# Graph network step with edge sorting, edge attention, message passing, MLP

A Trainium2 kernel in raw Bass, and a series of changes to it. Each change is traced through the code, then its result is given.

The kernel runs as a series of blocks, each with its own semaphores apart from the six in `w["dma"]`, which blocks share for gpsimd DMAs: two on-chip sorts of the edge list, dense passes over 98 blocks of 512 nodes, and passes over 50 groups of 512 edges. In most blocks the sync engine loads, gpsimd stores or issues indirect gathers and scatters and in some also computes, and the tensor, vector and scalar engines compute. In the passes `pipelined` gives every engine its list of stages with lags, as an unrolled prologue, a `Fori` loop and an unrolled tail. Stages of different engines are ordered by one semaphore per product, read through `done`, and slot reuse by `done` with an offset or by DMA completion counts such as `stored` and `scattered`. When a block closes, `new_block` resets the gpsimd DMA queue and clears the block's semaphores.

## The inputs

The reference program's inputs, by name, type and shape:

~~~text
x: float32 [50000, 128]
src: int32 [25000]
dst: int32 [25000]
edge_attr_128: float32 [25000, 128]
edge_weight: float32 [25000]
L0_gnn_lin_w: float32 [128, 128]
L0_gnn_att_src: float32 [1, 8, 16]
L0_gnn_att_dst: float32 [1, 8, 16]
L0_gnn_gat_bias: float32 [128]
L0_gnn_proj_w: float32 [128, 128]
L0_gnn_proj_b: float32 [128]
L0_gnn_ln_gamma: float32 [128]
L0_gnn_ln_beta: float32 [128]
L1_gnn_globals_g: float32 [1, 128]
L1_gnn_W_e_k: float32 [128, 128]
L1_gnn_W_e_b: float32 [128]
L1_gnn_eps: float32 [1, 1]
L1_gnn_W1: float32 [256, 512]
L1_gnn_b1: float32 [512]
L1_gnn_W2: float32 [512, 128]
L1_gnn_b2: float32 [128]
L2_gnn_factors: float32 [50000, 128]
L2_gnn_Wm: float32 [256, 128]
L2_gnn_bm: float32 [128]
L2_gnn_Wc: float32 [256, 128]
L2_gnn_bc: float32 [128]
L3_gnn_weight: float32 [128, 128]
L3_gnn_bias: float32 [1, 128]
L3_gnn_ln_gamma: float32 [128]
L3_gnn_ln_beta: float32 [128]
~~~

## The kernel

This version passes the check below. Parts that the changes do not touch are left out, as marked.

~~~python
import concourse.bass as bass
from concourse import mybir
from contextlib import ExitStack
F32, I32, BF16 = mybir.dt.float32, mybir.dt.int32, mybir.dt.bfloat16
ALU = mybir.AluOpType
ACT = mybir.ActivationFunctionType
P = 128
D = 128
N, E = 50000, 25000
HEADS, HD = 8, 16
HID = 512
SLOTS = 4
BLK = P * SLOTS
NBLK = 98
NPAD = NBLK * BLK
TILES = 196
EPAD = TILES * P
GROUPS = 50
SROWS = (GROUPS + 2) * BLK + 16
PAD_ROWS = SROWS - EPAD
AW = D + 2 * HEADS
XW = D + 2
LO = 256
LN_EPS = 1e-5
SKIP = 1.0e6
LOWEST = -3.0e38
class Tally:
    def __init__(self, eng, sem, per):
        self.eng, self.sem, self.per = eng, sem, per
    def begin(self, turn):
        self.base, self.n = turn * self.per, 0
    def inc(self, instruction):
        self.n += 1
        instruction.then_inc(self.sem, 1)
    def wait(self):
        self.eng.wait_ge(self.sem, self.base + self.n)
    def end(self):
        assert self.n == self.per, f"per must be {self.n}"
def tables(nc):
    def dram(name, rows, cols):
        return nc.dram_tensor(name, (rows, cols), F32).ap()
    return {
        "att": dram("t_att", NPAD, AW), "gat": dram("t_gat", NPAD, D),
        "x1": dram("t_x1", NPAD, XW), "x2": dram("t_x2", NPAD, XW), "x3": dram("t_x3", NPAD, XW),
        "sum_dst": dram("t_sum_dst", NPAD, D), "sum_src": dram("t_sum_src", NPAD, D),
        "by_dst": dram("t_by_dst", SROWS, 4), "by_src": dram("t_by_src", SROWS, 4),
    }
def blocks4(table, row):
    return table[bass.ds(row, BLK), :].rearrange("(p j) d -> p j d", p=P)
def new_block(nc, ctx, sems):
    def zero():
        with nc.Block() as after:
            @after.gpsimd
            def _(pool):
                pool.dma_reset()
                for s in sems:
                    pool.sem_clear(s)
    ctx.callback(zero)
    return ctx.enter_context(nc.Block())
def prepare(nc, a, w):
    with ExitStack() as c:
        loaded, folded, vec, step = (c.enter_context(nc.semaphore(n)) for n in
                                     ("w_loaded", "w_folded", "w_vec", "w_step"))
        ps = c.enter_context(nc.psum_tensor("w_ps", [P, 4, 512], F32))
        att = c.enter_context(nc.sbuf_tensor("w_att", [P, 2], F32))
        attm = c.enter_context(nc.sbuf_tensor("w_attm", [P, 2 * HEADS], F32))
        linw = c.enter_context(nc.sbuf_tensor("w_linw", [P, D], F32))
        gatb = c.enter_context(nc.sbuf_tensor("w_gatb", [P, D], F32))
        projb = c.enter_context(nc.sbuf_tensor("w_projb", [P, D], F32))
        w1b = c.enter_context(nc.sbuf_tensor("w_w1b", [P, HID], F32))
        glob = c.enter_context(nc.sbuf_tensor("w_glob", [P, 1], F32))
        b1 = c.enter_context(nc.sbuf_tensor("w_b1", [P, 4], F32))
        block = new_block(nc, c, [loaded, folded, vec, step])
        loads = [(w["ident"][:, :], a["ident"]), (w["hmask"][:, :], a["hmask"]), (w["expand"][:, :], a["expand"]),
                 (w["wl"][:, 0:D], a["linwT"]), (w["proj"][:, :], a["projT"]), (linw[:, :], a["linw"]),
# ... lines 76 to 82 left out
                 (w["w3"][:, :], a["w3"]), (w["b3"][:, :], a["b3"]), (w["g3"][:, :], a["g3"]), (w["be3"][:, :], a["be3"])]
        @block.sync
        def _(sp):
            for dst, src in loads:
                sp.dma_start(dst, src).then_inc(loaded, 16)
        @block.vector
        def _(dve):
            nc.vector.memset(w["eps"][:, :], LN_EPS)
            dve.wait_ge(loaded, 16 * len(loads))
            for k in range(2):
                nc.vector.tensor_scalar(attm[:, k * HEADS:(k + 1) * HEADS], w["hmask"][:, :], att[:, k:k + 1], None,
                                        ALU.mult).then_inc(vec, 1)
            nc.vector.tensor_scalar(w["eps1"][:, :], w["eps1"][:, :], 1.0, None, ALU.add).then_inc(step, 1)
            dve.wait_ge(folded, 1)
            nc.vector.tensor_copy(w["wl"][:, D:AW], ps[:, 0, 0:2 * HEADS])
            nc.vector.tensor_tensor(w["c0"][:, :], ps[:, 1, 0:D], projb[:, :], ALU.add)
            nc.vector.tensor_tensor(w["b1"][:, :], ps[:, 2, 0:4], b1[:, :], ALU.add).then_inc(step, 1)
            dve.wait_ge(step, 2)
        @block.tensor
        def _(pe):
            pe.wait_ge(loaded, 16 * len(loads))
            pe.wait_ge(vec, 2)
            nc.tensor.matmul(ps[:, 0, 0:2 * HEADS], linw[:, :], attm[:, :], start=True, stop=True)
            nc.tensor.matmul(ps[:, 1, 0:D], gatb[:, :], w["proj"][:, :], start=True, stop=True)
            for k in range(4):
                last = nc.tensor.matmul(ps[:, 2, k:k + 1], w1b[:, k * D:(k + 1) * D], glob[:, :], start=True, stop=True)
            last.then_inc(folded, 1)
def sort_edges(nc, a, w, t, which):
    col, row = a[which + "_col"], a[which + "_row"]
    out = t["by_dst" if which == "dst" else "by_src"]
    STEPS = TILES // SLOTS
    with ExitStack() as c:
        def sb(name, shape, dt=F32):
            return c.enter_context(nc.sbuf_tensor(f"s{which}_{name}", shape, dt))
        sems = []
        def sem(name):
            sems.append(c.enter_context(nc.semaphore(f"s{which}_{name}")))
# ... lines 120 to 133 left out
        cnt_ps = c.enter_context(nc.psum_tensor(f"s{which}_cnt", [P, 2, LO], F32))
        look_ps = c.enter_context(nc.psum_tensor(f"s{which}_look", [P, 2, 512], F32))
        base_ps = c.enter_context(nc.psum_tensor(f"s{which}_base", [P, 512], F32))
# ... lines 137 to 144 left out
        def _(sp):
            for dst, src in ((srcc[:, :], a["src_col"]), (dstc[:, :], a["dst_col"]), (rec[:, :, 2:4], a["rec_col"]),
                             (iota[:, :], a["iota"]), (iotap[:, :], a["iotap"]), (tri[:, :, :], a["tri"])):
                sp.dma_start(dst, src).then_inc(loaded, 16)
            sp.dma_start(out[EPAD:SROWS, :], a["sentinel"]).then_inc(loaded, 16)
            sp.sem_inc(rows_free, 1)
            with sp.Fori(0, STEPS) as i:
                sp.wait_ge(rows_free, i + 1)
                sp.dma_start(krow[:, :], row[:, bass.ds(i * BLK, BLK)].to_broadcast([P, BLK])).then_inc(rows_in, 16)
            sp.wait_ge(loaded, 16 * 7)
        @block.gpsimd
        def _(pool):
            limit = pool.to_reg(SROWS - 1)
            def scatter(g, u):
                pool.wait_ge(p4_ready, g + 1)
                pool.sem_inc(gate, 1)
                for j in range(SLOTS):
                    nc.gpsimd.indirect_dma_start(out, bass.IndirectOffsetOnAxis(ap=pos4[:, u, j:j + 1], axis=0),
                                                 rec4[:, u, j, :], None, bounds_check=limit,
                                                 oob_is_err=False).then_inc(sent[u], 16)
            with pool.Fori(0, STEPS // 2) as i:
                for u in range(2):
                    scatter(2 * i + u, u)
            scatter(STEPS - 1, 0)
            pool.wait_ge(sent[0], 16 * SLOTS * (STEPS - STEPS // 2))
            pool.wait_ge(sent[1], 16 * SLOTS * (STEPS // 2))
# ... lines 171 to 245 left out
        def _(act):
            with act.Fori(0, TILES, 2) as i:
                for u in range(2):
                    act.wait_ge(updated, SLOTS + i + u)
                    act.wait_ge(seeded, 1)
                    act.wait_ge(looked, SLOTS + i + u - 1)
                    nc.scalar.activation(count[:, u, :, :], cnt_ps[:, :, :], ACT.Copy).then_inc(copied, 1)
        @block.tensor
        def _(pe):
# ... lines 255 to 275 left out
            with pe.Fori(0, STEPS) as i:
                pe.wait_ge(hot_t, i + 1)
                for j in range(SLOTS):
                    pe.wait_ge(copied, i * SLOTS + j + 1)
                    pe.wait_ge(picked, i * SLOTS + j + 1)
                    for k in range(2):
                        last = nc.tensor.matmul(look_ps[:, j % 2, 0:LO], oh_t[:, k, j * P:(j + 1) * P],
                                                count[:, j % 2, k, :], start=(k == 0), stop=(k == 1))
                    last.then_inc(looked, 1)
                    pe.wait_ge(hots, TILES + i * SLOTS + j + 1)
                    count_tile(j).then_inc(updated, 1)
AHEAD = 4
def done(eng, sem, g, before=0):
    eng.wait_ge(sem, g + (AHEAD + 1 - before))
def pipelined(eng, stages, count, unroll):
    longest = max(lag for _, lag in stages)
    turns = (count - longest) // unroll
    def step(tau, i):
        for stage, lag in stages:
            at = tau - lag
            if i is None:
                if 0 <= at < count:
                    stage(at, at // unroll, at % unroll)
            else:
                stage(i * unroll + at, i + at // unroll, at % unroll)
    for tau in range(longest):
        step(tau, None)
    with eng.Fori(0, turns) as i:
        for u in range(unroll):
            step(longest + u, i)
    for tau in range(longest + turns * unroll, count + longest):
        step(tau, None)
class Phase:
    def __init__(self, nc, ctx, name):
        self.nc, self.ctx, self.name, self.steps, self.all = nc, ctx, name, [], []
        self.gate = self.sem("gate")
    def sb(self, name, shape, dt=F32):
        return self.ctx.enter_context(self.nc.sbuf_tensor(f"{self.name}_{name}", shape, dt))
    def ps(self, name, shape):
        return self.ctx.enter_context(self.nc.psum_tensor(f"{self.name}_{name}", shape, F32))
    def sem(self, name):
        self.all.append(self.ctx.enter_context(self.nc.semaphore(f"{self.name}_{name}")))
        return self.all[-1]
# ... lines 319 to 322 left out
    def sems(self, name, n):
        return [self.sem(f"{name}{k}") for k in range(n)]
    def step(self, *names):
        made = [self.sem(n) for n in names]
        self.steps += made
        return made
    def apart(self, eng):
        eng.sem_inc(self.gate, 1)
    def start(self, eng):
        for s in self.steps:
            eng.sem_inc(s, AHEAD)
def transposes4(nc, out, src, ident):
    for j in range(SLOTS):
        last = nc.tensor.transpose(out[:, j * P:(j + 1) * P], src[:, j, 0:D], ident[:, :])
    return last
def stats4(ph, tally, src, st, mv):
# ... lines 339 to 342 left out
    tally.wait()
    ph.apart(tally.eng)
    for j in range(SLOTS):
        last = nc.vector.bn_aggr(mv[:, j, :], st[:, j, :])
# ... lines 347 to 351 left out
def attention_inputs(nc, a, w, t):
    with ExitStack() as c:
# ... lines 354 to 357 left out
        psT, psO = ph.ps("psT", [P, 2, BLK]), ph.ps("psO", [P, 2, SLOTS, LO])
        loaded, stored = ph.sems("loaded", 2), ph.dma(w, 2)
        s_stat, s_sd, s_rs, s_h, s_tr, s_hT, s_mm, s_o = ph.step("stat", "sd", "rs", "h", "tr", "hT", "mm", "o")
        ch1, ch2 = ph.sems("ch", 2)
        block = new_block(nc, c, ph.all)
        @block.sync
        def _(sp):
            ph.start(sp)
            def load(g, q, b):
                done(sp, s_h, g, 2)
                sp.dma_start(x[:, b], blocks4(a["x"], g * BLK)).then_inc(loaded[b], 16)
            pipelined(sp, [(load, 0)], NBLK, 2)
        @block.gpsimd
        def _(pool):
            def store(g, q, b):
                done(pool, s_o, g)
                pool.dma_start(blocks4(t["att"], g * BLK), o[:, b]).then_inc(stored[b], 16)
                pool.dma_start(blocks4(t["gat"], g * BLK), o[:, b, :, 0:D]).then_inc(stored[b], 16)
            pipelined(pool, [(store, 0)], NBLK, 2)
            for b in range(2):
                pool.wait_ge(stored[b], 16 * NBLK)
        @block.vector
        def _(dve):
# ... lines 381 to 389 left out
                done(dve, s_sd, g)
                done(dve, s_h, g, 2)
                c2.begin(g)
                c2.inc(nc.vector.reciprocal(rs[:, b, :], sd[:, b, :]))
                c2.wait()
                nc.vector.scalar_tensor_tensor(nm[:, b, :], mv[:, b, :, 0], -1.0, rs[:, b, :], ALU.mult, ALU.mult).then_inc(s_rs, 1)
                c2.end()
            def evacuate(g, q, b):
                done(dve, s_mm, g)
                dve.wait_ge(stored[b], q * 32)
                nc.vector.tensor_copy(o[:, b], psO[:, b, :, 0:AW]).then_inc(s_o, 1)
            pipelined(dve, [(scale, 1), (stats, 0), (evacuate, 2)], NBLK, 2)
        @block.scalar
        def _(act):
            def deviation(g, q, b):
                done(act, s_stat, g)
                done(act, s_rs, g, 2)
                nc.scalar.activation(sd[:, b, :], mv[:, b, :, 1], ACT.Sqrt, bias=w["eps"][:, :]).then_inc(s_sd, 1)
            def relu(g, q, b):
                done(act, s_rs, g)
                done(act, s_tr, g, 2)
                normalise4(nc, h[:, b], x[:, b], lambda j: rs[:, b, j:j + 1], lambda j: nm[:, b, j:j + 1], ACT.Relu).then_inc(s_h, 1)
            def evacuate(g, q, b):
                done(act, s_tr, g)
                done(act, s_mm, g, 2)
                nc.scalar.activation(hT[:, b], psT[:, b], ACT.Copy).then_inc(s_hT, 1)
            pipelined(act, [(deviation, 0), (relu, 1), (evacuate, 2)], NBLK, 2)
        @block.tensor
        def _(pe):
            def turn(g, q, b):
                done(pe, s_h, g)
                done(pe, s_hT, g, 2)
                transposes4(nc, psT[:, b], h[:, b], w["ident"]).then_inc(s_tr, 1)
            def project(g, q, b):
                done(pe, s_hT, g)
                done(pe, s_o, g, 2)
                for j in range(SLOTS):
                    last = nc.tensor.matmul(psO[:, b, j, 0:AW], hT[:, b, j * P:(j + 1) * P], w["wl"][:, :], start=True, stop=True)
                last.then_inc(s_mm, 1)
            pipelined(pe, [(turn, 0), (project, 1)], NBLK, 2)
def attention_outputs(nc, a, w, t):
    with ExitStack() as c:
# ... lines 432 to 436 left out
        psT, psO = ph.ps("psT", [P, 2, BLK]), ph.ps("psO", [P, 2, BLK])
        loaded, stored = ph.sems("loaded", 2), ph.dma(w, 2)
        s_xb, s_tr, s_gT, s_mm, s_st1, s_sd1, s_rs1, s_y, s_st2, s_sd2, s_xo = ph.step(
            "xb", "tr", "gT", "mm", "st1", "sd1", "rs1", "y", "st2", "sd2", "xo")
        ch1, ch2, ch3, ch4 = ph.sems("ch", 4)
        block = new_block(nc, c, ph.all)
        @block.sync
        def _(sp):
            ph.start(sp)
            def load(g, q, b):
                done(sp, s_xb, g, 2)
                done(sp, s_tr, g, 2)
                sp.dma_start(ga[:, b], blocks4(t["gat"], g * BLK)).then_inc(loaded[b], 16)
                sp.dma_start(x[:, b], blocks4(a["x"], g * BLK)).then_inc(loaded[b], 16)
            pipelined(sp, [(load, 0)], NBLK, 2)
        @block.gpsimd
        def _(pool):
            def shift(g, q, b):
                pool.wait_ge(loaded[b], q * 32 + 32)
                done(pool, s_st2, g, 2)
                nc.gpsimd.tensor_tensor(xb[:, b], x[:, b], w["be0"][:, :].unsqueeze(1).to_broadcast([P, SLOTS, D]), ALU.add).then_inc(s_xb, 1)
            def store(g, q, b):
                done(pool, s_xo, g)
                pool.dma_start(blocks4(t["x1"], g * BLK), xo[:, b]).then_inc(stored[b], 16)
            pipelined(pool, [(shift, 0), (store, 2)], NBLK, 2)
            for b in range(2):
                pool.wait_ge(stored[b], 16 * (NBLK // 2))
        @block.vector
        def _(dve):
# ... lines 466 to 477 left out
                done(dve, s_sd1, g)
                c2.begin(g)
                c2.inc(nc.vector.reciprocal(rs[:, b, :], sd[:, 0, b, :]))
                c2.wait()
                nc.vector.scalar_tensor_tensor(nm[:, b, :], mv[:, 0, b, :, 0], -1.0, rs[:, b, :], ALU.mult, ALU.mult).then_inc(s_rs1, 1)
                c2.end()
            def second(g, q, b):
                done(dve, s_y, g)
                done(dve, s_xb, g)
                dve.wait_ge(stored[b], q * 16)
                c3.begin(g)
                c3.inc(nc.vector.tensor_tensor(y[:, b], y[:, b], w["g0"][:, :].unsqueeze(1).to_broadcast([P, SLOTS, D]), ALU.mult))
                c3.wait()
                c3.inc(nc.vector.tensor_tensor(xo[:, b, :, 0:D], y[:, b], xb[:, b], ALU.add))
                c3.wait()
                stats4(ph, c3, xo[:, b], st[:, 1, b], mv[:, 1, b]).then_inc(s_st2, 1)
                c3.end()
            def finish(g, q, b):
                done(dve, s_sd2, g)
# ... lines 497 to 504 left out
            def evacuate(g, q, b):
                done(act, s_tr, g)
                done(act, s_mm, g, 2)
                nc.scalar.activation(gT[:, b], psT[:, b], ACT.Copy).then_inc(s_gT, 1)
# ... lines 509 to 520 left out
        def _(pe):
            def turn(g, q, b):
                pe.wait_ge(loaded[b], q * 32 + 32)
                done(pe, s_gT, g, 2)
                transposes4(nc, psT[:, b], ga[:, b], w["ident"]).then_inc(s_tr, 1)
            def project(g, q, b):
                done(pe, s_gT, g)
                done(pe, s_st1, g, 2)
                for j in range(SLOTS):
                    last = nc.tensor.matmul(psO[:, b, j * P:(j + 1) * P], gT[:, b, j * P:(j + 1) * P], w["proj"][:, :], start=True, stop=True)
                last.then_inc(s_mm, 1)
            pipelined(pe, [(turn, 0), (project, 1)], NBLK, 2)
def mlp(nc, a, w, t):
    with ExitStack() as c:
# ... lines 535 to 538 left out
        psT, psH, psO = ph.ps("psT", [P, 2, BLK]), ph.ps("psH", [P, 4, BLK]), ph.ps("psO", [P, 2, BLK])
        loaded, stored = ph.sems("loaded", 2), ph.dma(w, 2)
        s_xb, s_h, s_hh, s_tr, s_hT, s_up, s_ra, s_rv, s_mm, s_st, s_sd, s_xo = ph.step(
            "xb", "h", "hh", "tr", "hT", "up", "ra", "rv", "mm", "st", "sd", "xo")
        up2 = ph.sem("up2")
        ch1, ch2 = ph.sems("ch", 2)
        block = new_block(nc, c, ph.all)
        @block.sync
        def _(sp):
            ph.start(sp)
            def load(g, q, b):
                done(sp, s_xb, g, 2)
                done(sp, s_h, g, 2)
                done(sp, s_hh, g, 2)
                sp.dma_start(x[:, b], blocks4(t["x1"], g * BLK)).then_inc(loaded[b], 16)
                sp.dma_start(ag[:, b], blocks4(t["sum_dst"], g * BLK)).then_inc(loaded[b], 16)
            pipelined(sp, [(load, 0)], NBLK, 2)
        @block.gpsimd
        def _(pool):
            def shift(g, q, b):
                pool.wait_ge(loaded[b], q * 32 + 32)
                done(pool, s_st, g, 2)
                nc.gpsimd.tensor_tensor(xb[:, b], x[:, b, :, 0:D], w["b2"][:, :].unsqueeze(1).to_broadcast([P, SLOTS, D]), ALU.add).then_inc(s_xb, 1)
            def store(g, q, b):
                done(pool, s_xo, g)
                pool.dma_start(blocks4(t["x2"], g * BLK), xo[:, b]).then_inc(stored[b], 16)
            pipelined(pool, [(shift, 0), (store, 2)], NBLK, 2)
            for b in range(2):
                pool.wait_ge(stored[b], 16 * (NBLK // 2))
        @block.vector
        def _(dve):
# ... lines 570 to 574 left out
            def evacuate(g, q, b):
                done(dve, s_tr, g)
                done(dve, s_up, g, 2)
                nc.vector.tensor_copy(hT[:, b], psT[:, b]).then_inc(s_hT, 1)
            def relu(g, q, b):
                done(dve, s_up, g)
                done(dve, s_mm, g, 2)
                for k in (2, 3):
                    last = nc.vector.tensor_scalar(r[:, b, k], psH[:, k], w["b1"][:, k:k + 1], 0.0, ALU.add, ALU.max)
                last.then_inc(s_rv, 1)
            def add(g, q, b):
                done(dve, s_mm, g)
                done(dve, s_xb, g)
                done(dve, s_sd, g, 2)
                dve.wait_ge(stored[b], q * 16)
                c1.begin(g)
                c1.inc(nc.vector.tensor_tensor(xo[:, b, :, 0:D], psO[:, b].rearrange("p (j d) -> p j d", j=SLOTS), xb[:, b], ALU.add))
                c1.wait()
                stats4(ph, c1, xo[:, b], st[:, b], mv[:, b]).then_inc(s_st, 1)
                c1.end()
            def finish(g, q, b):
                done(dve, s_sd, g)
                c2.begin(g)
                c2.inc(nc.vector.reciprocal(xo[:, b, :, D:D + 1], sd[:, b, :].unsqueeze(2)))
# ... lines 599 to 645 left out
def factor_update(nc, a, w, t):
    with ExitStack() as c:
# ... lines 648 to 651 left out
        psT, psA, psO = ph.ps("psT", [P, 2, BLK]), ph.ps("psA", [P, 2, BLK]), ph.ps("psO", [P, 2, BLK])
        loaded, stored = ph.sems("loaded", 2), ph.dma(w, 2)
        s_h, s_xh, s_ta, s_th, s_aT, s_hT, s_mm, s_st, s_sd, s_xo = ph.step("h", "xh", "ta", "th", "aT", "hT", "mm", "st", "sd", "xo")
        ch1, ch2 = ph.sems("ch", 2)
        block = new_block(nc, c, ph.all)
        @block.sync
        def _(sp):
            ph.start(sp)
            def load(g, q, b):
                done(sp, s_xh, g, 2)
                done(sp, s_ta, g, 2)
                sp.dma_start(ag[:, b], blocks4(t["sum_src"], g * BLK)).then_inc(loaded[b], 16)
                sp.dma_start(x[:, b], blocks4(t["x2"], g * BLK)).then_inc(loaded[b], 16)
            pipelined(sp, [(load, 0)], NBLK, 2)
        @block.gpsimd
        def _(pool):
            def add(g, q, b):
                done(pool, s_h, g)
                done(pool, s_st, g, 2)
                nc.gpsimd.tensor_tensor(xh[:, b], x[:, b, :, 0:D], h[:, b], ALU.add).then_inc(s_xh, 1)
            def store(g, q, b):
                done(pool, s_xo, g)
                pool.dma_start(blocks4(t["x3"], g * BLK), xo[:, b]).then_inc(stored[b], 16)
            pipelined(pool, [(add, 0), (store, 2)], NBLK, 2)
            for b in range(2):
                pool.wait_ge(stored[b], 16 * (NBLK // 2))
        @block.vector
        def _(dve):
            c1, c2 = Tally(dve, ch1, 3), Tally(dve, ch2, 1)
            def evacuate(g, q, b):
                done(dve, s_ta, g)
                done(dve, s_mm, g, 2)
                nc.vector.tensor_copy(aT[:, b], psA[:, b]).then_inc(s_aT, 1)
            def add(g, q, b):
                done(dve, s_mm, g)
                done(dve, s_xh, g)
                done(dve, s_sd, g, 2)
                dve.wait_ge(stored[b], q * 16)
                c1.begin(g)
                c1.inc(nc.vector.tensor_tensor(o[:, b], psO[:, b].rearrange("p (j d) -> p j d", j=SLOTS),
                                        w["bc"][:, :].unsqueeze(1).to_broadcast([P, SLOTS, D]), ALU.add))
                c1.wait()
                c1.inc(nc.vector.scalar_tensor_tensor(xo[:, b, :, 0:D], o[:, b], 0.0, xh[:, b], ALU.max, ALU.add))
                c1.wait()
                stats4(ph, c1, xo[:, b], st[:, b], mv[:, b]).then_inc(s_st, 1)
                c1.end()
            def finish(g, q, b):
# ... lines 699 to 712 left out
            def evacuate(g, q, b):
                done(act, s_th, g)
                done(act, s_mm, g, 2)
                nc.scalar.activation(hT[:, b], psT[:, b], ACT.Copy).then_inc(s_hT, 1)
# ... lines 717 to 739 left out
def graph_output(nc, a, w, t, out):
    with ExitStack() as c:
# ... lines 742 to 747 left out
        psT, psO = ph.ps("psT", [P, 2, BLK]), ph.ps("psO", [P, 2, BLK])
        loaded, stored = ph.sems("loaded", 2), ph.dma(w, 2)
        s_xb, s_tr, s_aT, s_mm, s_z, s_zm, s_e, s_st, s_ve, s_rs, s_nm, s_y, s_xo = ph.step(
            "xb", "tr", "aT", "mm", "z", "zm", "e", "st", "ve", "rs", "nm", "y", "xo")
# ... lines 752 to 755 left out
        def _(sp):
            ph.start(sp)
            def load(g, q, b):
                done(sp, s_xb, g, 2)
                done(sp, s_tr, g, 2)
                sp.dma_start(ag[:, b], blocks4(t["sum_src"], g * BLK)).then_inc(loaded[b], 16)
                sp.dma_start(x[:, b], blocks4(t["x3"], g * BLK)[:, :, 0:D]).then_inc(loaded[b], 16)
            pipelined(sp, [(load, 0)], NBLK, 2)
        @block.gpsimd
        def _(pool):
            nc.gpsimd.memset(half[:, :], -0.5).then_inc(s_half, 1)
            pool.wait_ge(s_half, 1)
            def clip(g, q, b):
                done(pool, s_z, g)
                done(pool, s_e, g, 2)
                ph.apart(pool)
                nc.gpsimd.tensor_scalar(zm[:, b], z[:, b], 0.0, None, ALU.min).then_inc(s_zm, 1)
            def shift(g, q, b):
                pool.wait_ge(loaded[b], q * 32 + 32)
                done(pool, s_xo, g, 2)
                nc.gpsimd.tensor_tensor(xb[:, b], x[:, b], w["be3"][:, :].unsqueeze(1).to_broadcast([P, SLOTS, D]), ALU.add).then_inc(s_xb, 1)
            def power(g, q, b):
                done(pool, s_st, g)
                done(pool, s_rs, g, 2)
                ph.apart(pool)
                nc.gpsimd.tensor_scalar(ve[:, b, :], mv[:, b, :, 1], LN_EPS, None, ALU.add).then_inc(s_ve, 1)
                done(pool, s_ve, g)
                done(pool, s_nm, g, 2)
                done(pool, s_y, g, 2)
                nc.gpsimd.tensor_tensor(rs[:, b, :], ve[:, b, :], half[:, :], ALU.pow).then_inc(s_rs, 1)
            def store(g, q, b):
                done(pool, s_xo, g)
                pool.dma_start(blocks4(out, g * BLK), xo[:, b]).then_inc(stored[b], 16)
            pipelined(pool, [(clip, 0), (shift, 0), (power, 1), (store, 3)], NBLK, 2)
            for b in range(2):
                pool.wait_ge(stored[b], 16 * (NBLK // 2))
        @block.vector
        def _(dve):
# ... lines 794 to 807 left out
                c1.wait()
                stats4(ph, c1, u[:, b], st[:, b], mv[:, b]).then_inc(s_st, 1)
                c1.end()
            def scale(g, q, b):
                done(dve, s_rs, g)
                nc.vector.scalar_tensor_tensor(nm[:, b, :], mv[:, b, :, 0], -1.0, rs[:, b, :], ALU.mult, ALU.mult).then_inc(s_nm, 1)
            def add(g, q, b):
                done(dve, s_y, g)
                done(dve, s_xb, g)
                dve.wait_ge(stored[b], q * 16)
                c2.begin(g)
                c2.inc(nc.vector.tensor_tensor(y[:, b], y[:, b], w["g3"][:, :].unsqueeze(1).to_broadcast([P, SLOTS, D]), ALU.mult))
                c2.wait()
                nc.vector.tensor_tensor(xo[:, b], y[:, b], xb[:, b], ALU.add).then_inc(s_xo, 1)
                c2.end()
            pipelined(dve, [(scale, 2), (elu, 1), (bias, 0), (add, 2)], NBLK, 2)
        @block.scalar
        def _(act):
            def evacuate(g, q, b):
                done(act, s_tr, g)
                done(act, s_mm, g, 2)
                nc.scalar.activation(aT[:, b], psT[:, b], ACT.Copy).then_inc(s_aT, 1)
# ... lines 830 to 841 left out
        def _(pe):
            def turn(g, q, b):
                pe.wait_ge(loaded[b], q * 32 + 32)
                done(pe, s_aT, g, 2)
                transposes4(nc, psT[:, b], ag[:, b], w["ident"]).then_inc(s_tr, 1)
            def project(g, q, b):
                done(pe, s_aT, g)
                done(pe, s_z, g, 2)
                for j in range(SLOTS):
                    last = nc.tensor.matmul(psO[:, b, j * P:(j + 1) * P], aT[:, b, j * P:(j + 1) * P], w["w3"][:, :], start=True, stop=True)
                last.then_inc(s_mm, 1)
            pipelined(pe, [(turn, 0), (project, 1)], NBLK, 2)
def clear_sums(nc, t):
    with ExitStack() as c:
        zero = c.enter_context(nc.sbuf_tensor("z_zero", [P, 8 * D], F32))
        ready, cleared = c.enter_context(nc.semaphore("z_ready")), c.enter_context(nc.semaphore("z_cleared"))
        block = new_block(nc, c, [ready, cleared])
        @block.vector
        def _(dve):
            nc.vector.memset(zero[:, :], 0.0).then_inc(ready, 1)
        @block.sync
        def _(sp):
            sp.wait_ge(ready, 1)
            with sp.Fori(0, NPAD // (8 * P)) as i:
                for table in (t["sum_dst"], t["sum_src"]):
                    sp.dma_start(table[bass.ds(i * 8 * P, 8 * P), :].rearrange("(p j) d -> p (j d)", p=P),
                                 zero[:, :]).then_inc(cleared, 16)
            sp.wait_ge(cleared, 2 * 16 * (NPAD // (8 * P)))
class Edges(Phase):
    def __init__(self, nc, ctx, w, name, table, key, first, second, widths):
# ... lines 872 to 879 left out
        self.psK, self.psB = self.ps("psK", [P, BLK]), self.ps("psB", [P, BLK])
        self.loaded, self.gathered, self.scattered = self.sems("loaded", 4), self.dma(w, 2), self.dma(w, 4)
        self.own, self.init = self.sem("own"), self.sem("init")
        self.s_idx, self.s_k, self.s_kr, self.s_flag, self.s_msg, self.s_scan, self.s_back, self.s_rows = self.step(
            "idx", "k", "kr", "flag", "msg", "scan", "back", "rows")
    def load(self, sp, users):
        def stage(g, q, m):
            for s in users:
                done(sp, s, g, 4)
            sp.dma_start(self.rec[:, m], self.table[bass.ds(g * BLK, BLK), :].rearrange("(j p) f -> p j f", p=P)).then_inc(self.loaded[m], 16)
            sp.dma_start(self.nxt[:, m], self.table[bass.ds(g * BLK + 1, BLK), self.key:self.key + 1].rearrange("(j p) f -> p (j f)", p=P),
                         allow_slow_non_contiguous=True).then_inc(self.loaded[m], 16)
        return stage
    def indices(self, dve):
        nc, tally = self.nc, Tally(dve, self.own, 1)
        def stage(g, q, m):
            dve.wait_ge(self.loaded[m], q * 32 + 32)
            dve.wait_ge(self.scattered[m], q * 16 * SLOTS)
            done(dve, self.s_idx, g, 1)
            tally.begin(g)
            for k, field in enumerate(self.fields):
                if field is not None:
                    nc.vector.tensor_copy(self.index[:, m, k], self.rec[:, m, :, field])
            tally.inc(nc.vector.tensor_tensor(self.same[:, m], self.nxt[:, m], self.rec[:, m, :, self.key], ALU.is_equal))
            tally.wait()
            nc.vector.scalar_tensor_tensor(self.index[:, m, 2], self.same[:, m], SKIP, self.rec[:, m, :, self.key],
                                           ALU.mult, ALU.add).then_inc(self.s_idx, 1)
            tally.end()
        return stage
    def flags(self, dve):
        def stage(g, q, m):
            b = m % 2
            done(dve, self.s_kr, g)
            done(dve, self.s_scan, g, 2)
            self.nc.vector.tensor_tensor(self.flag[:, b], self.kr[:, b, 1:BLK + 1], self.kr[:, b, 0:BLK], ALU.is_equal).then_inc(self.s_flag, 1)
        return stage
    def clear(self, dve):
        self.nc.vector.memset(self.kr[:, 1, BLK:BLK + 1], -1.0)
        self.nc.vector.memset(self.sums[:, 1, BLK - 1:BLK], 0.0).then_inc(self.init, 1)
        dve.wait_ge(self.init, 1)
    def evacuate(self, dve):
        def stage(g, q, m):
            b = m % 2
            done(dve, self.s_back, g)
            dve.wait_ge(self.scattered[(m + 2) % 4], (q + m // 2) * 16 * SLOTS)
            self.nc.vector.tensor_copy(self.rows[:, b], self.psB[:, :].rearrange("p (j d) -> p j d", j=SLOTS)).then_inc(self.s_rows, 1)
        return stage
    def run_pool(self, pool, tables, target, users):
        nc = self.nc
        limits = [pool.to_reg(x.shape[0] - 1) for x in tables]
        last = pool.to_reg(NPAD - 1)
        def gather(g, q, m):
            b = m % 2
            done(pool, self.s_idx, g)
            for s in users:
                done(pool, s, g, 2)
            self.apart(pool)
            for k, x in enumerate(tables):
                for j in range(SLOTS):
                    nc.gpsimd.indirect_dma_start(self.got[k][:, b, j, :], None, x,
                                                 bass.IndirectOffsetOnAxis(ap=self.index[:, m, k, j:j + 1], axis=0),
                                                 bounds_check=limits[k], oob_is_err=True).then_inc(self.gathered[b], 16)
        def scatter(g, q, m):
            done(pool, self.s_rows, g)
            self.apart(pool)
            for j in range(SLOTS):
                nc.gpsimd.indirect_dma_start(target, bass.IndirectOffsetOnAxis(ap=self.index[:, m, 2, j:j + 1], axis=0),
                                             self.rows[:, m % 2, j, :], None, bounds_check=last, oob_is_err=False
                                             ).then_inc(self.scattered[m], 16)
        pipelined(pool, [(gather, 0), (scatter, 2)], GROUPS, 4)
        for b in range(2):
            pool.wait_ge(self.gathered[b], 16 * SLOTS * len(tables) * (GROUPS // 2))
        for m in range(4):
            pool.wait_ge(self.scattered[m], 16 * SLOTS * ((GROUPS + 3 - m) // 4))
    def arrived(self, eng, q, m, tables):
        eng.wait_ge(self.gathered[m % 2], (2 * q + m // 2 + 1) * 16 * SLOTS * tables)
    def key_rows(self, pe):
        def stage(g, q, m):
            pe.wait_ge(self.loaded[m], q * 32 + 32)
            done(pe, self.s_kr, g, 1)
            for j in range(SLOTS):
                last = self.nc.tensor.transpose(self.psK[:, j * P:(j + 1) * P],
                                                self.rec[:, m, j, self.key:self.key + 1].to_broadcast([P, P]), self.ident[:, :])
            last.then_inc(self.s_k, 1)
        return stage
    def back(self, pe):
        def stage(g, q, m):
            done(pe, self.s_scan, g)
            done(pe, self.s_rows, g, 1)
            for j in range(SLOTS):
                last = self.nc.tensor.transpose(self.psB[:, j * P:(j + 1) * P], self.sums[:, m % 2, j * P:(j + 1) * P], self.ident[:, :])
            last.then_inc(self.s_back, 1)
        return stage
    def key_copy(self, act):
        def stage(g, q, m):
            b = m % 2
            done(act, self.s_k, g)
            done(act, self.s_kr, g, 1)
            done(act, self.s_flag, g, 2)
            act.wait_ge(self.init, 1)
            self.nc.scalar.activation(self.kr[:, b, 0:1], self.kr[:, 1 - b, BLK:BLK + 1], ACT.Copy)
            self.nc.scalar.activation(self.kr[:, b, 1:BLK + 1], self.psK[:, :], ACT.Copy).then_inc(self.s_kr, 1)
        return stage
def message_edges(nc, a, w, t, layer):
    with ExitStack() as c:
        if layer == 1:
            ph = Edges(nc, c, w, "F1", t["by_dst"], 1, 0, 2, [XW, D])
            tables, target = [t["x1"], a["edge_attr"]], t["sum_dst"]
        elif layer == 2:
            ph = Edges(nc, c, w, "F2", t["by_src"], 0, 0, 1, [XW, D])
            tables, target = [t["x2"], a["factors"]], t["sum_src"]
        else:
            ph = Edges(nc, c, w, "F3", t["by_src"], 0, 1, None, [XW])
            tables, target = [t["x3"]], t["sum_src"]
        ph.ident = w["ident"]
        nt = len(tables)
        h = ph.sb("h", [P, 2, SLOTS, D])
        bT, hT, msg = ph.sb("bT", [P, 2, BLK]), ph.sb("hT", [P, 2, BLK]), ph.sb("msg", [P, 2, BLK])
        zc, zb, ex, den, num = (ph.sb(n, [P, 2, BLK]) for n in ("zc", "zb", "ex", "den", "num"))
        psE, psH, psZ = ph.ps("psE", [P, BLK]), ph.ps("psH", [P, BLK]), ph.ps("psZ", [P, 2, BLK])
        s_h, s_hw, s_te, s_bT, s_th, s_hT, s_z, s_zb, s_zc, s_ex = ph.step("h", "hw", "te", "bT", "th", "hT", "z", "zb", "zc", "ex")
        ch = ph.sem("ch")
        block = new_block(nc, c, ph.all)
        @block.sync
        def _(sp):
            ph.start(sp)
            pipelined(sp, [(ph.load(sp, [ph.s_idx, ph.s_k] + ([s_hw] if layer == 3 else [])), 0)], GROUPS, 4)
        @block.gpsimd
        def _(pool):
            ph.run_pool(pool, tables, target, [s_h] + ([s_te] if nt == 2 else []))
        @block.vector
        def _(dve):
# ... lines 1012 to 1069 left out
            def evacuate(g, q, m):
                done(act, s_th, g)
                done(act, s_z, g, 2)
                nc.scalar.activation(hT[:, m % 2], psH[:, :], ACT.Copy).then_inc(s_hT, 1)
# ... lines 1074 to 1125 left out
def attention_edges(nc, a, w, t):
    with ExitStack() as c:
# ... lines 1128 to 1140 left out
        def heads(x):
            return x.unsqueeze(3).to_broadcast([P, SLOTS, HEADS, HD])
        def split(x):
            return x.rearrange("p j (h f) -> p j h f", h=HEADS)
        @block.sync
        def _(sp):
            ph.start(sp)
            pipelined(sp, [(ph.load(sp, [ph.s_idx, ph.s_k]), 0)], GROUPS, 4)
        @block.gpsimd
        def _(pool):
            ph.run_pool(pool, [t["att"], t["att"]], t["gat"], [ph.s_rows])
        @block.vector
        def _(dve):
# ... lines 1154 to 1203 left out
                done(dve, ph.s_scan, g, 1)
                done(dve, ph.s_back, g, 2)
                nc.vector.tensor_tensor_scan(dsum[:, b], r[:, b], psP[0:HEADS, :], dsum[:, 1 - b, BLK - 1:BLK], ALU.mult, ALU.add)
                nc.vector.tensor_tensor_scan(ph.sums[:, b], rS[:, b], psM[:, :], ph.sums[:, 1 - b, BLK - 1:BLK],
                                             ALU.mult, ALU.add).then_inc(ph.s_scan, 1)
            def finish(g, q, m):
                b = m % 2
                done(dve, ph.s_back, g)
                done(dve, ph.s_rows, g, 1)
                dve.wait_ge(ph.scattered[(m + 2) % 4], (q + m // 2) * 16 * SLOTS)
                c3.begin(g)
                nc.vector.tensor_tensor(dn[:, b], psD[:, :, :], p_[:, b, 1], ALU.add)
                c3.inc(nc.vector.tensor_tensor(split(t1[:, b]), split(ph.got[1][:, b, :, 0:D]), heads(p_[:, b, 1]), ALU.mult))
                c3.wait()
                nc.vector.reciprocal(rd[:, b], dn[:, b])
                c3.inc(nc.vector.tensor_tensor(t2[:, b], t1[:, b], ph.psB[:, :].rearrange("p (j d) -> p j d", j=SLOTS), ALU.add))
                c3.wait()
                nc.vector.tensor_tensor(split(ph.rows[:, b]), split(t2[:, b]), heads(rd[:, b]), ALU.mult).then_inc(ph.s_rows, 1)
                c3.end()
            pipelined(dve, [(ph.indices(dve), 0), (scan, 2), (ph.flags(dve), 1), (logits, 1), (finish, 2), (maximum, 1)], GROUPS, 4)
        @block.scalar
        def _(act):
# ... lines 1226 to 1235 left out
            def spread(g, q, m):
                done(act, s_mm, g)
                done(act, ph.s_scan, g, 2)
                nc.scalar.activation(rS[:, m % 2], psR[:, :], ACT.Copy).then_inc(s_rS, 1)
            pipelined(act, [(ph.key_copy(act), 0), (decay, 1), (weights, 1), (spread, 1)], GROUPS, 4)
        @block.tensor
        def _(pe):
# ... lines 1243 to 1275 left out
def program(nc, a, out):
    t = tables(nc)
    with ExitStack() as c:
        def sb(name, shape):
            return c.enter_context(nc.sbuf_tensor("k_" + name, shape, F32))
# ... lines 1281 to 1286 left out
        w["dma"] = [c.enter_context(nc.semaphore(f"pool_dma{k}")) for k in range(6)]
# ... lines 1288 to 1300 left out
def kernel(**inputs):
# ... lines 1302 to 1304 left out
    v = {k: np.asarray(x) for k, x in inputs.items()}
    def rows(x, count, fill=0):
        full = np.full((count,) + x.shape[1:], fill, x.dtype)
        full[:x.shape[0]] = x
        return full
# ... lines 1310 to 1318 left out
    arrays = {
# ... lines 1320 to 1323 left out
        "sentinel": np.tile(np.array([[N, N, 0, 0]], np.float32), (PAD_ROWS, 1)),
# ... lines 1325 to 1338 left out
    a = {n: nc.dram_tensor(f"in_{n}", x.shape, mybir.dt.from_np(x.dtype), kind="ExternalInput").ap() for n, x in arrays.items()}
    out = nc.dram_tensor("out_x", (NPAD, D), F32, kind="ExternalOutput").ap()
# ... lines 1341 to 1344 left out
~~~

## The check

Each version is built for the chip and then run in the instruction-level simulator with its race detector on. The run must end, and the outputs must be finite and agree with the reference within bounds. A version can fail by a data race (a PSUM bank conflict among them), a semaphore race, a deadlock, NaN or inf, wrong values, a read of memory that it has not written, or a refusal by the build. The simulator fills memory that was never written with NaN and refuses most reads of bytes that still belong to an earlier tile.

## Change 1, to the kernel above

~~~diff
--- before.py
+++ after.py
@@ -287,9 +287,13 @@
 AHEAD = 4
 def done(eng, sem, g, before=0):
     eng.wait_ge(sem, g + (AHEAD + 1 - before))
+def reused(eng, sem, value):
+    if not (isinstance(value, int) and value == 0):
+        eng.wait_ge(sem, value)
 def pipelined(eng, stages, count, unroll):
     longest = max(lag for _, lag in stages)
-    turns = (count - longest) // unroll
+    head = longest + unroll
+    turns = (count - head) // unroll
     def step(tau, i):
         for stage, lag in stages:
             at = tau - lag
@@ -484,7 +488,7 @@
             def second(g, q, b):
                 done(dve, s_y, g)
                 done(dve, s_xb, g)
-                dve.wait_ge(stored[b], q * 16)
+                reused(dve, stored[b], q * 16)
                 c3.begin(g)
                 c3.inc(nc.vector.tensor_tensor(y[:, b], y[:, b], w["g0"][:, :].unsqueeze(1).to_broadcast([P, SLOTS, D]), ALU.mult))
                 c3.wait()
@@ -586,7 +590,7 @@
                 done(dve, s_mm, g)
                 done(dve, s_xb, g)
                 done(dve, s_sd, g, 2)
-                dve.wait_ge(stored[b], q * 16)
+                reused(dve, stored[b], q * 16)
                 c1.begin(g)
                 c1.inc(nc.vector.tensor_tensor(xo[:, b, :, 0:D], psO[:, b].rearrange("p (j d) -> p j d", j=SLOTS), xb[:, b], ALU.add))
                 c1.wait()
@@ -921,7 +925,7 @@
         def stage(g, q, m):
             b = m % 2
             done(dve, self.s_back, g)
-            dve.wait_ge(self.scattered[(m + 2) % 4], (q + m // 2) * 16 * SLOTS)
+            reused(dve, self.scattered[(m + 2) % 4], (q + m // 2) * 16 * SLOTS)
             self.nc.vector.tensor_copy(self.rows[:, b], self.psB[:, :].rearrange("p (j d) -> p j d", j=SLOTS)).then_inc(self.s_rows, 1)
         return stage
     def run_pool(self, pool, tables, target, users):
@@ -1210,7 +1214,7 @@
                 b = m % 2
                 done(dve, ph.s_back, g)
                 done(dve, ph.s_rows, g, 1)
-                dve.wait_ge(ph.scattered[(m + 2) % 4], (q + m // 2) * 16 * SLOTS)
+                reused(dve, ph.scattered[(m + 2) % 4], (q + m // 2) * 16 * SLOTS)
                 c3.begin(g)
                 nc.vector.tensor_tensor(dn[:, b], psD[:, :, :], p_[:, b, 1], ALU.add)
                 c3.inc(nc.vector.tensor_tensor(split(t1[:, b]), split(ph.got[1][:, b, :, 0:D]), heads(p_[:, b, 1]), ALU.mult))
~~~

The change computes `turns` in `pipelined` from a new `head` of `longest + unroll`, and replaces four waits on `stored` and `scattered` with `reused`, which emits no wait for a Python integer zero. Two things are to be checked: whether the prologue, the `Fori` and the tail together run every stage once for each block in order, and whether every wait that `reused` omits guards a buffer with no earlier store outstanding.

`head` enters only the formula for `turns`; the prologue, the `Fori` and the tail still use `longest`. With 98 blocks, `unroll` 2 and `longest` 2, `turns` is (98 - 4) // 2 = 47. The prologue runs steps 0 and 1, the loop 2 to 95, the tail 96 to 99. With 50 groups, `unroll` 4 and `longest` 2 there are 11 turns: 0 and 1, then 2 to 45, then 46 to 51. The ranges meet without gap or overlap, and `if 0 <= at < count` gives each stage each index once.

`reused` omits a wait only for a Python integer zero. In the loop `q` contains the loop variable `i`, so those waits are emitted. In the prologue and tail `q` is `at // unroll`. `q * 16` is zero only for blocks 0 and 1, the first users of the two slots. `(q + m // 2) * 16 * SLOTS` is zero only for groups 0 and 1, the first users of the two `rows` slots. No store or scatter from those slots exists yet, and a wait for zero on a counter that starts at zero orders nothing.

Verdict: it passes the check.

Result: the version passed the check.

## Change 2, on top of change 1

~~~diff
--- before.py
+++ after.py
@@ -302,12 +302,12 @@
                     stage(at, at // unroll, at % unroll)
             else:
                 stage(i * unroll + at, i + at // unroll, at % unroll)
-    for tau in range(longest):
+    for tau in range(head):
         step(tau, None)
     with eng.Fori(0, turns) as i:
         for u in range(unroll):
-            step(longest + u, i)
-    for tau in range(longest + turns * unroll, count + longest):
+            step(head + u, i)
+    for tau in range(head + turns * unroll, count + longest):
         step(tau, None)
 class Phase:
     def __init__(self, nc, ctx, name):
@@ -400,7 +400,7 @@
                 c2.end()
             def evacuate(g, q, b):
                 done(dve, s_mm, g)
-                dve.wait_ge(stored[b], q * 32)
+                reused(dve, stored[b], q * 32)
                 nc.vector.tensor_copy(o[:, b], psO[:, b, :, 0:AW]).then_inc(s_o, 1)
             pipelined(dve, [(scale, 1), (stats, 0), (evacuate, 2)], NBLK, 2)
         @block.scalar
@@ -690,7 +690,7 @@
                 done(dve, s_mm, g)
                 done(dve, s_xh, g)
                 done(dve, s_sd, g, 2)
-                dve.wait_ge(stored[b], q * 16)
+                reused(dve, stored[b], q * 16)
                 c1.begin(g)
                 c1.inc(nc.vector.tensor_tensor(o[:, b], psO[:, b].rearrange("p (j d) -> p j d", j=SLOTS),
                                         w["bc"][:, :].unsqueeze(1).to_broadcast([P, SLOTS, D]), ALU.add))
@@ -818,7 +818,7 @@
             def add(g, q, b):
                 done(dve, s_y, g)
                 done(dve, s_xb, g)
-                dve.wait_ge(stored[b], q * 16)
+                reused(dve, stored[b], q * 16)
                 c2.begin(g)
                 c2.inc(nc.vector.tensor_tensor(y[:, b], y[:, b], w["g3"][:, :].unsqueeze(1).to_broadcast([P, SLOTS, D]), ALU.mult))
                 c2.wait()
@@ -898,7 +898,7 @@
         nc, tally = self.nc, Tally(dve, self.own, 1)
         def stage(g, q, m):
             dve.wait_ge(self.loaded[m], q * 32 + 32)
-            dve.wait_ge(self.scattered[m], q * 16 * SLOTS)
+            reused(dve, self.scattered[m], q * 16 * SLOTS)
             done(dve, self.s_idx, g, 1)
             tally.begin(g)
             for k, field in enumerate(self.fields):
~~~

The change makes `pipelined` unroll its first `head` steps and start the loop and the tail from `head`, and turns the remaining slot-reuse waits on `stored` and `scattered` into `reused` calls. Two things are to be checked: whether `step(head + u, i)` and the tail give each stage every block once with the right `q` and buffer, and whether each wait skipped by `reused` concerns a buffer's first use.

The prologue now ends at `head`, the loop starts there, and the tail starts at `head + turns * unroll`. For 98 blocks and `longest` 2, `head` is 4 and `turns` 47: steps 0 to 3, 4 to 97, 98 and 99. For 50 groups and `longest` 2, `head` is 6 and `turns` 11: steps 0 to 5, 6 to 49, 50 and 51. In the loop block `i * unroll + at` gets `i + at // unroll` and `at % unroll`, which are its quotient and remainder by `unroll`. So `q` and the buffer index belong to that block, and the ranges join exactly.

The added `reused` calls take `q * 32`, `q * 16` and `q * 16 * SLOTS`. Each is an integer zero only where `at < unroll`: blocks 0 and 1 for `o` and `xo`, groups 0 to 3 for `index[:, m]`. Those are the first writes to the slots. From `q` equal to 1 the wait is emitted and asks for `q` earlier blocks: two DMAs of 16 each on `stored` in `attention_inputs`, one in the other node passes, and four scatters per group on `scattered[m]`.

Verdict: it passes the check.

Result: the version passed the check.

## Change 3, to the kernel above

~~~diff
--- before.py
+++ after.py
@@ -947,8 +947,6 @@
                                              self.rows[:, m % 2, j, :], None, bounds_check=last, oob_is_err=False
                                              ).then_inc(self.scattered[m], 16)
         pipelined(pool, [(gather, 0), (scatter, 2)], GROUPS, 4)
-        for b in range(2):
-            pool.wait_ge(self.gathered[b], 16 * SLOTS * len(tables) * (GROUPS // 2))
         for m in range(4):
             pool.wait_ge(self.scattered[m], 16 * SLOTS * ((GROUPS + 3 - m) // 4))
     def arrived(self, eng, q, m, tables):
~~~

The change removes the two final waits on `gathered` from `run_pool`, leaving the waits on `scattered` as the last ones that the gpsimd engine makes in the block. Two things are to be checked: whether every gather has completed before `pool.dma_reset()` runs, and whether the last increments of `gathered` are ordered, through waits such as `arrived` and those on `scattered`, before `pool.sem_clear(s)` clears that semaphore.

Each group adds `16 * SLOTS * len(tables)` to `gathered[b]`, and each of the two semaphores serves 25 groups. `arrived` asks for `(2 * q + m // 2 + 1) * 16 * SLOTS * tables`. For groups 48 and 49 `q` is 12 and `m` is 0 and 1, so the factor is 25 on each semaphore, the same total as the removed waits. The removed lines stood at the end of gpsimd's program and ordered no read of `got` on another engine, so in the kernel above those readers already hold this count. By the Trainium skill, "DMA: Bandwidth & Descriptors", only the full count shows that data has landed; with it every gather is complete.

The engine that waits for the last count does so inside the block. The block closes before `zero` opens `after`, because `ctx.callback(zero)` was registered first, so both `pool.dma_reset()` and `pool.sem_clear(s)` follow the last increment. The scatters keep their own waits: 13, 13, 12 and 12 groups of 64 on the four `scattered` semaphores, 50 groups in all. Nothing on `gathered` is outstanding at the clear.

Verdict: it passes the check.

Result: the version passed the check.
